# A change to a kernel

A Trainium2 kernel in raw Bass. Each change is traced through the code before it is run; then its result is given, and at the end why.

## The inputs

From the reference program:

~~~python
kernel_name = 'mk_adaln_d1_jaxref_r8_71baa8'
_drawn_inputs = setup_inputs
def setup_inputs(seed: int=0):
    np.random.seed(seed)
    _w = jnp.asarray
    def _L0_attn_setup():
        import jax, jax.numpy as jnp
        import numpy as np
        HIDDEN = 256
        KEY = 256
        EPS = 1e-05
        key = jax.random.key(seed)
        k1, k2, k3 = jax.random.split(key, 3)
        B, S = (4, 256)
        x = jax.random.normal(k1, (B, S, HIDDEN), dtype=jnp.float32)
        bq = 1.0 / np.sqrt(HIDDEN)
        qkv = jax.random.uniform(k2, (HIDDEN, KEY * 3), minval=-bq, maxval=bq, dtype=jnp.float32)
        bo = 1.0 / np.sqrt(KEY)
        o_proj = jax.random.uniform(k3, (KEY, HIDDEN), minval=-bo, maxval=bo, dtype=jnp.float32)
        gamma = jnp.ones((HIDDEN,), dtype=jnp.float32)
        beta = jnp.zeros((HIDDEN,), dtype=jnp.float32)
        return {'x': x, 'qkv': qkv, 'o_proj': o_proj, 'gamma': gamma, 'beta': beta}
    _L0_attn_in = _L0_attn_setup()
    def _L0_ffn_setup():
        import jax, jax.numpy as jnp
        import numpy as np
        TOP_K = 4
        key = jax.random.key(seed)
        ks = jax.random.split(key, 8)
        B, S, D, E, H, HS = (2, 256, 256, 16, 128, 512)
        scaled = lambda k, shape, fan: jax.random.normal(k, shape, jnp.float32) * fan ** (-0.5)
        return {'x': jax.random.normal(ks[0], (B, S, D), jnp.float32), 'w_router': scaled(ks[1], (D, E), D), 'we1': scaled(ks[2], (E, D, H), D), 'we3': scaled(ks[3], (E, D, H), D), 'we2': scaled(ks[4], (E, H, D), H), 'ws1': scaled(ks[5], (D, HS), D), 'ws3': scaled(ks[6], (D, HS), D), 'ws2': scaled(ks[7], (HS, D), HS)}
    _L0_ffn_in = _L0_ffn_setup()
    _L0_c = _w((lambda *s: np.random.randn(*s).astype(np.float32) * 0.05)(2, 256))
    _L0_wmod = _w((lambda *s: np.random.randn(*s).astype(np.float32) * 0.05)(256, 6 * 256) * 256 ** (-0.5))
    _d = {'L0_attn_x': _L0_attn_in['x'], 'L0_attn_qkv': _L0_attn_in['qkv'], 'L0_attn_o_proj': _L0_attn_in['o_proj'], 'L0_attn_gamma': _L0_attn_in['gamma'], 'L0_attn_beta': _L0_attn_in['beta'], 'L0_ffn_w_router': _L0_ffn_in['w_router'], 'L0_ffn_we1': _L0_ffn_in['we1'], 'L0_ffn_we3': _L0_ffn_in['we3'], 'L0_ffn_we2': _L0_ffn_in['we2'], 'L0_ffn_ws1': _L0_ffn_in['ws1'], 'L0_ffn_ws3': _L0_ffn_in['ws3'], 'L0_ffn_ws2': _L0_ffn_in['ws2'], 'L0_c': _L0_c, 'L0_wmod': _L0_wmod}
    _x0 = _d['L0_attn_x']
    _d['L0_attn_x'] = jax.random.normal(jax.random.fold_in(jax.random.key(seed), 1), (2, 1024, 256), dtype=_x0.dtype)
    del _x0
    return _d
def setup_inputs(seed=0):
    import zlib
    import numpy as np
    out = dict(_drawn_inputs(seed))
    spreads = {'L0_attn_gamma': (1.0, 0.6), 'L0_attn_beta': (0.0, 0.8)}
    factors = {'L0_attn_qkv': 5.127,
     'L0_attn_o_proj': 5.288,
     'L0_ffn_w_router': 3.585,
     'L0_ffn_we1': 3.366,
     'L0_ffn_we3': 3.273,
     'L0_ffn_we2': 3.227,
     'L0_ffn_ws1': 7.321,
     'L0_ffn_ws3': 6.899,
     'L0_ffn_ws2': 6.845}
    for name, (base, spread) in spreads.items():
        noise = np.random.default_rng([zlib.crc32(name.encode()), seed]).standard_normal(out[name].shape)
        drawn = base * np.exp(spread * noise) if base else spread * noise
        out[name] = jnp.asarray(drawn.astype(out[name].dtype))
    for name, factor in factors.items():
        out[name] = (out[name] * factor).astype(out[name].dtype)
    return out
~~~

## The kernel

This version passes the check below. Parts that the changes do not touch are left out, as marked.

~~~python
from contextlib import ExitStack
import concourse.bass as bass
from concourse import mybir
F32 = mybir.dt.float32
F32R = mybir.dt.float32r
ALU = mybir.AluOpType
ACT = mybir.ActivationFunctionType
AX = mybir.AxisListType
P = 128
D = 256
DC = D // P
B, S = 2, 1024
T = B * S
NT = S // P
TILES = B * NT
E = 16
TOPK = 4
H = 128
HS = 512
SH = HS // H
EX = SH + E
TB = 512
NB = T // TB
BT = TB // P
EPS = 1e-5
BANK = 512
MASKED = -1e30
GATE_FLOOR = 0.25
W1, W3, W2, WX = 0, D, 2 * D, 3 * D
UN = 4
NG = EX // UN
PEELED = 3
FIRST = -5
LAST = TILES
KEY_SLOTS = NT + 2
SPLIT_MM = 3
EARLY, MID = 11, 16
def slot_of(t):
    return t if t < KEY_SLOTS else t - KEY_SLOTS
def key_runs(first, end):
    runs = []
    for t in range(first, end):
        if runs and slot_of(t) == runs[-1][1] + runs[-1][2]:
            runs[-1][2] += 1
        else:
            runs.append([t - first, slot_of(t), 1])
    return runs
def units_of(t):
    row, i = divmod(t, NT)
    first = row * UNITS + (i if i < BT else BT + 2 * (i - BT))
    return [(first + n // BT, n, min(BT, i + 1 - n)) for n in range(0, i + 1, BT)]
UNITS = BT + 2 * (NT - BT)
PT_RING = 3
ROUTE = NT + 3
def tile_of_unit(u):
    row, v = divmod(u, UNITS)
    return row * NT + (v if v < BT else BT + (v - BT) // 2)
R_SHIFTED = NT + 1
R_ROW = R_SHIFTED + 15
def adaln_block(nc, x, qkv, o_proj, gamma, beta, w_router, we1, we3, we2, ws1, ws3, ws2, c_in, wmod, out):
    cw_dram = nc.dram_tensor("cw_rows", (EX, T), F32, kind="Internal").ap()
    ctx = ExitStack()
    with ctx:
        def sb(name, shape, dt=F32):
            return ctx.enter_context(nc.sbuf_tensor(name, shape, dt))
        def sem(name):
            return ctx.enter_context(nc.semaphore(name))
        w_raw = sb("w_raw", [P, EX, WX])
        h2T_hi = sb("h2T_hi", [P, DC, T], F32R)
        h2T_lo = sb("h2T_lo", [P, DC, T], F32R)
        x1 = sb("x1", [P, B * NT, D])
# ... lines 72 to 77 left out
        wr_hi = sb("wr_hi", [P, DC, P], F32R)
        wr_lo = sb("wr_lo", [P, DC, P], F32R)
        logits = sb("logits", [P, TILES, E])
        cols = sb("cols", [P, 4, DC])
        silu_c = sb("silu_c", [P, B, DC])
        minus_half = sb("minus_half", [P, 1])
        eps = sb("eps", [P, 1])
        bn = sb("bn", [P, 3, 4, 6])
        mv = sb("mv", [P, 3, 4, 2])
        veps = sb("veps", [P, 3, 4])
        rstd = sb("rstd", [P, 3, 4])
        shift = sb("shift", [P, 3, 4])
        negmax = sb("negmax", [P, 4])
        rowsum = sb("rowsum", [P, 4])
        rinv = sb("rinv", [P, 4])
        rpool = sb("rpool", [P, 17408], F32R)
        def r_part(at, n):
            return rpool[:, at:at + n]
        KS = KEY_SLOTS * P
        V_HI, Q_HI, V_LO, Q_LO = 0, KEY_SLOTS * D, KEY_SLOTS * D + 2 * D, 2 * KEY_SLOTS * D + 2 * D
# ... lines 98 to 109 left out
        def vq(v0, q0, t):
            at = v0 + slot_of(t) * D
            apart = q0 + t % 2 * D - at
            return r_part(at, 2 * apart).rearrange("p (two x) -> p two x", two=2)[:, :, 0:D]
# ... lines 114 to 116 left out
        G_HI, G_LO = V_HI + (NT - 2) * D, V_LO + (NT - 2) * D
# ... lines 118 to 120 left out
        def f_part(at, n):
            return fpool[:, at:at + n]
# ... lines 123 to 125 left out
        logitsT = fpool[0:E, 2048:2048 + S]
# ... lines 127 to 144 left out
        h2f = stage[:, 2048:2560].rearrange("p (s c t) -> p s c t", s=2, c=DC)
# ... lines 146 to 152 left out
        need = rt[:, 704:712].rearrange("p (t e) -> p t e", e=1)
        total = rt[:, 712:720].rearrange("p (t e) -> p t e", e=1)
        ps = ctx.enter_context(nc.psum_tensor("ps", [P, 8, BANK], F32))
        X0, Y0, Y1, TR = 4, 6, 7, 6
        def score_banks(t):
            return ps[:, 2 * (t % 2):2 * (t % 2) + 2, :].rearrange("p b n -> p (b n)")[:, 0:(t % NT + 1) * P]
        def pv_bank(t):
            return 2 * (t % 2) + 1 if t < TILES - 1 else Y1
        s_ld_c, s_ld_cols, s_ld_qkv, s_ld_o, s_ld_wr = (sem(n) for n in (
            "ld_c", "ld_cols", "ld_qkv", "ld_o", "ld_wr"))
        s_ld_wmod = [sem(f"ld_wmod{n}") for n in range(3)]
        s_ld_w = sem("ld_w_early")
        s_ld_w2 = sem("ld_w_last")
        s_ld_w3 = sem("ld_w_middle")
# ... lines 167 to 171 left out
        s_const, s_ones, s_siluc, s_silub, s_gt, s_wt_mm, s_wt_a, s_wt_d = (sem(n) for n in (
            "const", "ones", "siluc", "silub", "gate_chain", "wT_mm", "wT_act", "wT_dve"))
        s_mod1_mm, s_ga_mm, s_cols_mm, s_gb_mm = (sem(n) for n in ("mod1_mm", "gate_a_mm", "mod_cols_mm", "gate_b_mm"))
        s_mod1, s_ga_raw, s_ga, s_cols, s_gb_raw = (sem(n) for n in (
            "mod1", "gate_a_raw", "gate_a", "mod_cols", "gate_b_raw"))
        s_gb = sem("gate_b")
        s_wr0 = sem("router_pad_zeroed")
        s_constr, s_wqk_mm, s_wvo_mm, s_wvo_raw, s_wvf = (sem(n) for n in (
            "const_r", "wqk_mm", "wvo_mm", "wvo_raw", "wvo_gated"))
        s_wqk_hi, s_wqk_lo, s_wvo_hi, s_wvo_lo, s_wr_hi, s_wr_lo = (sem(n) for n in (
            "wqk_hi", "wqk_lo", "wvo_hi", "wvo_lo", "router_w_hi", "router_w_lo"))
        tl = {n: sem("t_" + n) for n in (
            "bn1", "stat1", "u", "h", "bn2", "stat2", "xlo", "negmax", "vqlo", "ptlo", "rinv", "x1", "bn3", "stat3",
            "hlo",
# ... lines 186 to 188 left out
        def done(eng, stage_, t):
            if t >= 0:
                eng.wait_ge(tl[stage_], t + 1)
        s_lgT_mm, s_lgT, s_lg_mm, s_lg = (sem(n) for n in ("logitsT_mm", "logitsT", "logits_mm", "logits_evac"))
# ... lines 193 to 200 left out
        def load_weights(eng, first, end, sem_):
            for c in range(DC):
                rows = slice(c * P, (c + 1) * P)
                for w, at in ((we1, W1), (we3, W3)):
                    eng.dma_start(w_raw[:, first:end, at + c * P:at + (c + 1) * P],
                                  w[first - SH:end - SH, rows, :].rearrange("e p h -> p e h")).then_inc(sem_, 16)
            eng.dma_start(w_raw[:, first:end, W2:WX],
                          we2[first - SH:end - SH].rearrange("e p d -> p e d")).then_inc(sem_, 16)
# ... lines 209 to 213 left out
            def token_tile(t):
                done(sp, "resid", t - 4)
                sp.dma_start(x_in[:, t % 4, :], x_t[t // NT, t % NT]).then_inc(s_x[t % 4], 16)
# ... lines 217 to 247 left out
            def weights(b, e, k, n):
                if not (isinstance(n, int) and n < 2):
                    sp.wait_ge(s_g, n - 2 + 1)
                row = cw_dram[e:e + 1, :] if isinstance(e, int) else cw_dram[bass.ds(e, 1), :]
                cut = row[:, b * TB:(b + 1) * TB] if isinstance(b, int) else row[:, bass.ds(b * TB, TB)]
                sp.dma_start(cwb[:, k % 2, :], cut.broadcast_to((P, TB))).then_inc(s_cwb[k % 2], 16)
            def store(b):
                sp.wait_ge(s_final, b + 1)
                dst = out_t[b] if isinstance(b, int) else out_t[bass.ds(b, 1)].rearrange("a p t d -> (a p) t d")
                sp.dma_start(dst, y_out).then_inc(s_out, 16)
            def group(b, g):
                for k in range(UN):
                    e = g * UN + k
                    weights(b, e, k, b * EX + e)
# ... lines 262 to 298 left out
        def _(pool):
# ... lines 300 to 310 left out
            def inverse_std(n, t, read_by):
                v, r = veps[:, n - 1, t % 4:t % 4 + 1], rstd[:, n - 1, t % 4:t % 4 + 1]
                done(pool, f"stat{n}", t)
                nc.gpsimd.tensor_tensor(v, mv[:, n - 1, t % 4, 1:2], eps[:], ALU.add).then_inc(tl[f"eps{n}"], 1)
                done(pool, f"eps{n}", t)
                done(pool, read_by, t - 4)
                nc.gpsimd.tensor_tensor(r, v, minus_half[:], ALU.pow).then_inc(tl[f"rstd{n}"], 1)
            def mean_shift(n, t):
                done(pool, f"rstd{n}", t)
                nc.gpsimd.tensor_scalar(shift[:, n - 1, t % 4:t % 4 + 1], mv[:, n - 1, t % 4, 0:1],
                                        rstd[:, n - 1, t % 4:t % 4 + 1], -1.0, ALU.mult, ALU.mult
                                        ).then_inc(tl[f"shift{n}"], 1)
            def norm_of_h(t):
                inverse_std(2, t, "xn")
                mean_shift(2, t)
            def residual(t):
                done(pool, "h", t)
                if t % NT == 0:
                    pool.wait_ge(s_ga, t // NT + 1)
                nc.gpsimd.tensor_tensor(x1[:, t, :], h[:, t % 2, :], mod[:, t // NT, 2 * D:3 * D], ALU.mult
                                        ).then_inc(tl["rmul"], 1)
                done(pool, "rmul", t)
                nc.gpsimd.tensor_tensor(x1[:, t, :], x1[:, t, :], x_in[:, t % 4, :], ALU.add
                                        ).then_inc(tl["resid"], 1)
            def norm2(t):
                inverse_std(3, t, "z2")
                mean_shift(3, t)
                done(pool, "shift3", t)
                done(pool, "h2T", t - 2)
                nc.gpsimd.tensor_scalar(z2[:, t % 2, :], x1[:, t, :], rstd[:, 2, t % 4:t % 4 + 1],
                                        shift[:, 2, t % 4:t % 4 + 1], ALU.mult, ALU.add).then_inc(tl["z2"], 1)
            def split_lo(e, k, n):
                pool.wait_ge(s_whi, n + 1)
                src = w_raw[:, e, :] if isinstance(e, int) else w_raw[:, bass.ds(e, 1), :].rearrange("p a w -> p (a w)")
                pool.nop(nofuse=True)
                nc.gpsimd.tensor_tensor(w_lo[k], src, w_hi[k].bitcast(F32), ALU.subtract
                                        ).then_inc(s_wlo, 1)
# ... lines 348 to 364 left out
            def finish(b):
                pool.wait_ge(s_gated, b + 1)
                x1_b = (x1[:, b * BT:(b + 1) * BT, :] if isinstance(b, int)
                        else x1[:, bass.ds(b * BT, BT), :])
                pool.nop(nofuse=True)
                nc.gpsimd.tensor_tensor(y_out, y_out, x1_b, ALU.add).then_inc(s_final, 1)
            def group(b, g, static=False, last=False):
                for k in range(UN):
                    e = g * UN + k + 2
                    if static and e >= EX:
                        if not last:
                            split_lo(e - EX, (k + 2) % UN, b * EX + e)
                    else:
                        split_lo(e, (k + 2) % UN, b * EX + e)
            def rest(b, first=1, last=False):
                with pool.Fori(first, NG - 1) as g:
                    group(b, g)
                group(b, NG - 1, static=True, last=last)
# ... lines 383 to 395 left out
            nc.gpsimd.tensor_tensor(y_out[:, 0:BT // 2, :], y_out[:, 0:BT // 2, :],
                                    x1[:, TILES - BT:TILES - BT // 2, :], ALU.add).then_inc(s_final_half[0], 1)
        @block.scalar
        def _(act):
            for n, sem_ in enumerate(s_ld_wmod):
                act.dma_start(wmod_sb[:, :, 2 * n * D:2 * (n + 1) * D],
                              wmod[:, 2 * n * D:2 * (n + 1) * D].rearrange("(c p) n -> p c n", p=P)).then_inc(sem_, 16)
                if n == 1:
                    act.dma_start(o_sb, o_proj.rearrange("(c p) n -> p c n", p=P)).then_inc(s_ld_o, 16)
            act.wait_ge(s_const, 4)
            nc.scalar.activation(silu_c[:, 0, 0:1], eps[:], ACT.Silu).then_inc(s_siluc, 1)
            act.wait_ge(s_ld_c, 16)
            act.wait_ge(s_siluc, 1)
            nc.scalar.activation(silu_c[:], cols[:, 2:4, :], ACT.Silu).then_inc(s_siluc, 1)
            act.wait_ge(s_const, 7)
            nc.scalar.activation(ident_r[:], ident[:], ACT.Copy).then_inc(s_constr, 1)
            nc.scalar.activation(mask_r[:], mask_raw, ACT.Copy).then_inc(s_constr, 1)
            act.wait_ge(s_wt_mm, 1)
            nc.scalar.activation(wT_sb[:, 0, :, :], ps[:, 6, :].rearrange("p (k c) -> p k c", k=DC), ACT.Copy
# ... lines 415 to 419 left out
            nc.scalar.activation(wqk_hi, ps[:, 6, :].rearrange("p (c d) -> p c d", c=DC), ACT.Copy,
                                 scale=D ** -0.5).then_inc(s_wqk_hi, 1)
            def wvo_copy():
                act.wait_ge(s_wvo_mm, 1)
                nc.scalar.activation(wT_sb[:, 2, :, :], ps[:, 7, :].rearrange("p (c d) -> p c d", c=DC), ACT.Copy
                                     ).then_inc(s_wvo_raw, 1)
            def wvo_split(b):
                act.wait_ge(s_wvf, b + 1)
                nc.scalar.activation(wvo_hi[:, b, :, :], wT_sb[:, b, :, :], ACT.Copy).then_inc(s_wvo_hi, 1)
            def gate_a_copy():
                act.wait_ge(s_ga_mm, 2)
                nc.scalar.activation(mod[:, 1, 2 * D:3 * D], ps[:, 3, 0:D], ACT.Copy).then_inc(s_ga_raw, 1)
            def gate_b_copy():
                act.wait_ge(s_gb_mm, 2)
                nc.scalar.activation(gate_b[:, 0:NB:2, :], ps[:, 5, :].rearrange("p (b d) -> p b d", b=B), ACT.Copy
                                     ).then_inc(s_gb_raw, 1)
            def router_weights():
                act.wait_ge(s_ld_wr, 16)
                nc.scalar.activation(wr_hi[:], wr_raw, ACT.Copy).then_inc(s_wr_hi, 1)
            def split_hi(e, k, n):
                if not (isinstance(n, int) and n < UN):
                    act.wait_ge(s_y, n - UN + 1)
                src = w_raw[:, e, :] if isinstance(e, int) else w_raw[:, bass.ds(e, 1), :].rearrange("p a w -> p (a w)")
                nc.scalar.activation(w_hi[k], src, ACT.Copy).then_inc(s_whi, 1)
            def silu_step(k, n):
                act.wait_ge(s_ab, n + 1)
                if not (isinstance(n, int) and n < 2):
                    act.wait_ge(s_glo, n - 2 + 1)
                else:
                    done(act, "resid", TILES - 1)
                nc.scalar.activation(act_g[:, k % 2, :], ps[:, 2 * (k % 2), :], ACT.Silu).then_inc(s_silu, 1)
            setup_part = {-2: [wvo_copy], -1: [gate_a_copy], 2: [gate_b_copy, lambda: wvo_split(1)],
                          3: [router_weights]}
            def router_exp(row):
                act.wait_ge(s_rt, row * R_ROW + R_SHIFTED)
                nc.scalar.activation(cw, cw, ACT.Exp).then_inc(s_rexp, 1)
            def cw_evac(row):
                act.wait_ge(s_cwT_mm, row + 1)
                nc.scalar.activation(cwT, ps[0:E, TR:TR + 2, :].rearrange("p b n -> p (b n)"), ACT.Copy
                                     ).then_inc(s_cwT, 1)
            def norm2_hi(t):
                done(act, "h2T", t)
                done(act, "hlo", t - 2)
                if t == 0:
                    act.wait_ge(s_cols, 1)
                for c in range(DC):
                    last = nc.scalar.activation(h2f[:, t % 2, c, :], ps[:, Y0, c * P:(c + 1) * P], ACT.Identity,
                                                scale=mod_cols[:, t // NT, 1, c:c + 1],
                                                bias=mod_cols[:, t // NT, 0, c:c + 1])
                last.then_inc(tl["h2f"], 1)
                done(act, "h2f", t)
                nc.scalar.activation(h2T_hi[:, :, t * P:(t + 1) * P], h2f[:, t % 2, :, :], ACT.Copy
                                     ).then_inc(tl["hhi"], 1)
            for s in range(FIRST, LAST + 1):
# ... lines 474 to 513 left out
                if 0 <= t < TILES:
# ... lines 515 to 518 left out
                    nc.scalar.activation(vq(V_HI, Q_HI, t), ps[:, Y1, :].rearrange("p (two x) -> p two x", two=2),
                                         ACT.Copy).then_inc(tl["vqhi"], 1)
                if s == -2:
                    wvo_split(0)
# ... lines 523 to 525 left out
                    done(act, "xT", t - 2)
                    nc.scalar.activation(xn[:, t % 2, :], h[:, t % 2, :], ACT.Identity,
                                         scale=rstd[:, 1, t % 4:t % 4 + 1], bias=shift[:, 1, t % 4:t % 4 + 1]
                                         ).then_inc(tl["xn"], 1)
                if 0 <= s - 2 < TILES:
                    norm2_hi(s - 2)
                if s == ROUTE:
                    act.wait_ge(s_lgT_mm, 1)
                    nc.scalar.activation(logitsT.rearrange("p (b n) -> p b n", n=BANK), ps[0:E, 1:4:2, :], ACT.Copy
                                         ).then_inc(s_lgT, 1)
                if s == ROUTE + 2:
                    router_exp(0)
                if s == LAST - 2:
                    act.wait_ge(s_ld_w, 10 * 16)
                    done(act, "vqlo", TILES - 1)
                    split_hi(0, 0, 0)
                    split_hi(1, 1, 1)
                if s == LAST - 1:
                    split_hi(2, 2, 2)
                    split_hi(3, 3, 3)
                    nc.scalar.activation(silu_c[:, 0, 0:1], eps[:], ACT.Silu).then_inc(s_siluc, 1)
            def g_hi_step(k, n):
                act.wait_ge(s_g, n + 1)
                if not (isinstance(n, int) and n < 2):
                    act.wait_ge(s_y, n - 2 + 1)
                nc.scalar.activation(g_hi[:, k % 2, :], act_g[:, k % 2, :], ACT.Copy).then_inc(s_ghi, 1)
            def evac(b):
                act.wait_ge(s_y, b * EX + EX)
                if not (isinstance(b, int) and b == 0):
                    act.wait_ge(s_yT_mm, b)
                nc.scalar.activation(yT[:, 0, :], ps[:, 4, :], ACT.Copy).then_inc(s_ya, 1)
            def group(b, g, static=False, evac_of=None, last=False):
                for k in range(UN):
                    n = b * EX + (g * UN + k)
                    silu_step(k, n)
                    e = g * UN + k + 2
                    if static and e >= EX:
                        if not last:
                            split_hi(e - EX, (k + 2) % UN, n + 2)
                    else:
                        split_hi(e, (k + 2) % UN, n + 2)
                    if k == 1 and evac_of is not None:
                        evac(evac_of)
                    g_hi_step(k, n)
            def rest(b, first=1, last=False):
                with act.Fori(first, NG - 1) as g:
                    group(b, g)
                group(b, NG - 1, static=True, last=last)
            def logits_row1():
                act.wait_ge(s_lgT_mm, 2)
                act.wait_ge(s_cwst, 16)
                nc.scalar.activation(logitsT, ps[0:E, TR:TR + 2, :].rearrange("p b n -> p (b n)"), ACT.Copy
                                     ).then_inc(s_lgT, 1)
            between = {(0, 2): lambda: norm2_hi(TILES - 1), (0, 3): logits_row1, (1, 2): lambda: router_exp(1),
                       (2, 1): lambda: cw_evac(1)}
            for g in range(PEELED):
# ... lines 582 to 599 left out
            rest(NB - 1, last=True)
            evac(NB - 1)
        @block.vector
        def _(dve):
            nc.vector.memset(silu_b, 1.0).then_inc(s_ones, 1)
            dve.wait_ge(s_ones, 1)
            dve.wait_ge(s_siluc, 2)
            for b in range(B):
                for c in range(DC):
                    nc.vector.tensor_scalar(silu_b[:, b, c, :], silu_b[:, b, c, :], silu_c[:, b, c:c + 1], None,
                                            ALU.mult).then_inc(s_silub, 1)
            dve.wait_ge(s_wt_mm, 2)
            nc.vector.tensor_copy(wT_sb[:, 1, :, :], ps[:, 7, :].rearrange("p (k c) -> p k c", k=DC)
                                  ).then_inc(s_wt_d, 1)
            def modulation1(b):
                dve.wait_ge(s_mod1_mm, b + 1)
                nc.vector.tensor_copy(mod[:, b, 0:D], ps[:, b, 0:D]).then_inc(s_mod1, 1)
                nc.vector.tensor_scalar(mod[:, b, D:2 * D], ps[:, b, D:2 * D], 1.0, None, ALU.add
                                        ).then_inc(s_mod1, 1)
            gates = [0]
            def gate(dst, src, tmp):
                def then(ins):
                    gates[0] += 1
                    ins.then_inc(s_gt, 1)
# ... lines 624 to 632 left out
            def gate_a(b):
                dst = mod[:, b, 2 * D:3 * D]
                if b == 0:
                    dve.wait_ge(s_ga_mm, 1)
                    gate(dst, ps[:, 2, 0:D], gate_tmp).then_inc(s_ga, 1)
                else:
                    dve.wait_ge(s_ga_raw, 1)
                    dve.wait_ge(s_ga, 1)
                    gate(dst, dst, gate_tmp).then_inc(s_ga, 1)
            def wqk_split():
                dve.wait_ge(s_wqk_hi, 1)
                nc.vector.scalar_tensor_tensor(out=wqk_lo, in0=ps[:, 6, :].rearrange("p (c d) -> p c d", c=DC),
                                               scalar=D ** -0.5, in1=wqk_hi.bitcast(F32), op0=ALU.mult,
                                               op1=ALU.subtract).then_inc(s_wqk_lo, 1)
            def wvo_gate(b):
                dve.wait_ge(s_wvo_raw, 1)
                dve.wait_ge(s_ga, b + 1)
                for c in range(DC):
                    last = nc.vector.tensor_tensor(wT_sb[:, b, c, :], wT_sb[:, 2, c, :], mod[:, b, 2 * D:3 * D],
                                                   ALU.mult)
                last.then_inc(s_wvf, 1)
            def wvo_split(b):
                dve.wait_ge(s_wvo_hi, b + 1)
                nc.vector.tensor_tensor(wvo_lo[:, b, :, :], wT_sb[:, b, :, :], wvo_hi[:, b, :, :].bitcast(F32),
                                        ALU.subtract).then_inc(s_wvo_lo, 1)
            def modulation2():
                dve.wait_ge(s_cols_mm, 1)
                for half in range(2):
                    for c in range(DC):
                        src = ps[:, 4, (half * DC + c) * B:(half * DC + c + 1) * B]
                        last = nc.vector.tensor_scalar(mod_cols[:, :, half, c], src, float(half), None, ALU.add)
                last.then_inc(s_cols, 1)
            def gate_b_chain():
                dve.wait_ge(s_gb_raw, 1)
                one, two = gate_b[:, 0:NB:2, :], gate_b[:, 1:NB:2, :]
                gate(one, one, two).then_inc(s_gb, 1)
                dve.wait_ge(s_gb, 1)
                nc.vector.tensor_copy(two, one).then_inc(s_gb, 1)
            def router_weights():
                dve.wait_ge(s_wr_hi, 1)
                nc.vector.tensor_tensor(wr_lo[:], wr_raw, wr_hi[:].bitcast(F32), ALU.subtract).then_inc(s_wr_lo, 1)
            setup_part = {-4: [lambda: modulation1(0)], -3: [wqk_split, lambda: gate_a(0), lambda: wvo_gate(0)],
                          0: [lambda: modulation1(1)], 1: [modulation2], 3: [lambda: wvo_split(1)],
                          4: [router_weights]}
            def stats(n, src, t):
                done(dve, f"stat{n}", t - 4)
                nc.vector.bn_stats(bn[:, n - 1, t % 4, :], src).then_inc(tl[f"bn{n}"], 1)
            def stats_end(n, t, *read_by):
                done(dve, f"bn{n}", t)
                for stage_ in read_by:
                    done(dve, stage_, t - 4)
                nc.vector.bn_aggr(mv[:, n - 1, t % 4, :], bn[:, n - 1, t % 4, :]).then_inc(tl[f"stat{n}"], 1)
            def x_lo(t):
                at = slot_of(t) * P
                done(dve, "xhi", t)
                nc.vector.tensor_tensor(xnT_lo[:, :, at:at + P], xf[:, t % 2, :, :],
                                        xnT_hi[:, :, at:at + P].bitcast(F32), ALU.subtract).then_inc(tl["xlo"], 1)
            def vq_lo(t):
                done(dve, "vqhi", t)
                nc.vector.tensor_tensor(vq(V_LO, Q_LO, t), ps[:, Y1, :].rearrange("p (two x) -> p two x", two=2),
                                        vq(V_HI, Q_HI, t).bitcast(F32), ALU.subtract).then_inc(tl["vqlo"], 1)
            def norm2_lo(t):
                done(dve, "hhi", t)
                nc.vector.tensor_tensor(h2T_lo[:, :, t * P:(t + 1) * P], h2f[:, t % 2, :, :],
                                        h2T_hi[:, :, t * P:(t + 1) * P].bitcast(F32), ALU.subtract
                                        ).then_inc(tl["hlo"], 1)
            chain = [0]
            def link(ins):
                chain[0] += 1
                ins.then_inc(s_rt, 1)
            def settle():
                dve.wait_ge(s_rt, chain[0])
            full = (P, NT, E)
            def route_top(row):
                lg = logits[:, row * NT:(row + 1) * NT, :]
                dve.wait_ge(s_lg_mm, row + 1)
                nc.vector.tensor_copy(lg, ps[:, Y0, 0:NT * E].rearrange("p (t e) -> p t e", e=E)).then_inc(s_lg, 1)
                dve.wait_ge(s_lg, row + 1)
                for t in range(NT):
                    link(nc.vector.max(top8[:, t, :], lg[:, t, :]))
                settle()
                dve.wait_ge(s_cwT_mm, row)
                link(nc.vector.tensor_tensor(cw, lg, top8[:, :, 0:1].broadcast_to(full), ALU.subtract))
                assert chain[0] == row * R_ROW + R_SHIFTED
# ... lines 717 to 764 left out
            for s in range(FIRST, LAST + 1):
# ... lines 766 to 821 left out
                    step(0, 0, 1, lambda: norm2_lo(TILES - 2))
                t = s - 1
                if 0 <= t < TILES:
                    done(dve, "rinv", t)
                    done(dve, "resid", t)
                    done(dve, "pv", t)
                    nc.vector.scalar_tensor_tensor(out=x1[:, t, :], in0=ps[:, pv_bank(t), 0:D],
                                                   scalar=rinv[:, t % 4:t % 4 + 1], in1=x1[:, t, :],
                                                   op0=ALU.mult, op1=ALU.add).then_inc(tl["x1"], 1)
                if 0 <= c < TILES:
                    stats_end(2, c, "shift2")
                if 0 <= t < TILES:
                    done(dve, "x1", t)
                    stats(3, x1[:, t, :], t)
                if 0 <= s - 2 < TILES and s < LAST:
                    norm2_lo(s - 2)
                if 0 <= t < TILES:
                    stats_end(3, t, "shift3")
                if s == 0:
                    gate_a(1)
                if s == 1:
                    wvo_gate(1)
                if s == ROUTE + 1:
                    route_top(0)
                if s == ROUTE + 2:
                    route_select(0)
                if s == ROUTE + 3:
                    route_weights(0)
            def evac(b):
                dve.wait_ge(s_y, b * EX + EX)
                if not (isinstance(b, int) and b == 0):
                    dve.wait_ge(s_yT_mm, b)
                nc.vector.tensor_copy(yT[:, 1, :], ps[:, 5, :]).then_inc(s_yd, 1)
            def gated(b):
                dve.wait_ge(s_yT_mm, b + 1)
                if not (isinstance(b, int) and b == 0):
                    dve.wait_ge(s_out, b * 16)
                g_b = gate_b[:, b:b + 1, :] if isinstance(b, int) else gate_b[:, bass.ds(b, 1), :]
                nc.vector.tensor_tensor(y_out, ps[:, TR:TR + 2, :].rearrange("p k (t d) -> p (k t) d", d=D),
                                        g_b.broadcast_to((P, BT, D)), ALU.mult).then_inc(s_gated, 1)
            def group(b, g, evac_of=None):
                for k in range(UN):
                    between = (lambda: evac(evac_of)) if k == 1 and evac_of is not None else None
                    step(k, b * EX + (g * UN + k), b * (EX // 2) + (g * 2 + (k // 2 + 1)), between)
            def rest(b, first=1):
                with dve.Fori(first, NG) as g:
                    group(b, g)
# ... lines 869 to 898 left out
        def _(pe):
            def split3(dst, w, x_, first, last):
                nc.tensor.matmul(dst, w[0], x_[0], start=first, stop=False)
                nc.tensor.matmul(dst, w[0], x_[1], start=False, stop=False)
                return nc.tensor.matmul(dst, w[1], x_[0], start=False, stop=last)
            def modulation(dst, n0, n1, b):
                for c in range(DC):
                    last = nc.tensor.matmul(dst, silu_b[:, b, c, :], wmod_sb[:, c, n0:n1], start=(c == 0),
                                            stop=(c == DC - 1))
                return last
# ... lines 909 to 934 left out
            last.then_inc(s_wvo_mm, 1)
            def modulation1():
                pe.wait_ge(s_silub, 4)
                modulation(ps[:, 1, :], 0, 2 * D, 1).then_inc(s_mod1_mm, 1)
            def gate_a():
                modulation(ps[:, 3, 0:D], 2 * D, 3 * D, 1).then_inc(s_ga_mm, 1)
            def modulation2():
                pe.wait_ge(s_ld_wmod[2], 16)
                for half in range(2):
                    for m in range(DC):
                        n0 = (3 + half) * D + m * P
                        for c in range(DC):
                            last = nc.tensor.matmul(ps[:, 4, (half * DC + m) * B:(half * DC + m + 1) * B],
                                                    wmod_sb[:, c, n0:n0 + P], silu_c[:, :, c],
                                                    start=(c == 0), stop=(c == DC - 1))
                last.then_inc(s_cols_mm, 1)
            def gate_b(b):
                modulation(ps[:, 5, b * D:(b + 1) * D], 5 * D, 6 * D, b).then_inc(s_gb_mm, 1)
            setup_part = {-1: [modulation1, gate_a, modulation2], 0: [lambda: gate_b(0)], 1: [lambda: gate_b(1)]}
            def transpose_back(t):
                done(pe, "z2", t)
                done(pe, "xf", min(t + 4, TILES - 1))
                done(pe, "h2f", t - 1)
                for c in range(DC):
                    last = nc.tensor.transpose(ps[:, Y0, c * P:(c + 1) * P], z2[:, t % 2, c * P:(c + 1) * P],
                                               ident[:])
                last.then_inc(tl["h2T"], 1)
            def logits_product(row, banks):
                done(pe, "hlo", (row + 1) * NT - 1)
                pe.wait_ge(s_wr_lo, 1)
                for half in range(S // TB):
                    tok = slice(row * S + half * TB, row * S + (half + 1) * TB)
                    for c in range(DC):
                        last = split3(ps[:, banks[half], :], (wr_hi[:, c, :], wr_lo[:, c, :]),
                                      (h2T_hi[:, c, tok], h2T_lo[:, c, tok]), c == 0, c == DC - 1)
                last.then_inc(s_lgT_mm, 1)
            def logits_back(row):
                pe.wait_ge(s_lgT, row + 1)
                for t in range(NT):
                    last = nc.tensor.transpose(ps[:, Y0, t * E:(t + 1) * E], logitsT[:, t * P:(t + 1) * P],
                                               ident[0:E, 0:E])
                last.then_inc(s_lg_mm, 1)
            def cw_rows(row):
                if row == 0:
                    done(pe, "h2f", TILES - 4)
                    done(pe, "vqlo", TILES - 1)
                pe.wait_ge(s_rt, (row + 1) * R_ROW)
                for t in range(NT):
                    last = nc.tensor.transpose(ps[0:E, TR + t // BT, (t % BT) * P:(t % BT + 1) * P], cw[:, t, :],
                                               ident[:])
                last.then_inc(s_cwT_mm, 1)
            def gate_up(b, k, n):
                pe.wait_ge(s_wlo, n + 1)
                if not (isinstance(n, int) and n < 2):
                    pe.wait_ge(s_up, n - 2 + 1)
                elif n == 1:
                    done(pe, "exp", TILES - 1)
                tok = slice(b * TB, (b + 1) * TB) if isinstance(b, int) else bass.ds(b * TB, TB)
                for bank, at_ in ((2 * (k % 2), W1), (2 * (k % 2) + 1, W3)):
                    if at_ == W3 and isinstance(n, int) and n == 0:
                        done(pe, "x1", TILES - 2)
                    for c in range(DC):
                        cols_ = slice(at_ + c * P, at_ + (c + 1) * P)
                        last = split3(ps[:, bank, :], (w_hi[k][:, cols_], w_lo[k][:, cols_]),
                                      (h2T_hi[:, c, tok], h2T_lo[:, c, tok]), c == 0, c == DC - 1)
                last.then_inc(s_ab, 1)
            for s in range(FIRST, LAST + 1):
# ... lines 1002 to 1010 left out
                    for u, first, n in units_of(t):
                        done(pe, "ptlo", u - 2)
                        for j in range(n):
                            last = nc.tensor.transpose(ps[:, X0 + u % 2, j * P:(j + 1) * P],
                                                       probs[:, t % 2, (first + j) * P:(first + j + 1) * P], ident[:])
                        last.then_inc(tl["pT"], 1)
                t = s
                if 0 <= t < TILES:
                    done(pe, "vqlo", t)
                    done(pe, "exp", t - 2)
                    if t == 0:
                        pe.wait_ge(s_constr, 2)
                        pe.wait_ge(s_mod1, 2)
                    if t == 1:
                        pe.wait_ge(s_ga, 1)
                    if t == NT + BT:
                        pe.wait_ge(s_lgT, 1)
                    row0, i = t // NT * NT, t % NT
                    for first in range(0, i + 1, BT):
                        end = min(first + BT, i + 1)
                        dst = ps[:, 2 * (t % 2) + first // BT, :]
                        own = end == i + 1
                        if first > 0:
# ... lines 1034 to 1078 left out
                if s == LAST:
                    gate_up(0, 1, 1)
                    transpose_back(s - 2)
                t = s - 1
                if 0 <= t < TILES:
                    done(pe, "x1", t - 2)
                    if t == 0:
                        pe.wait_ge(s_mod1, 4)
                    if t == 1:
                        pe.wait_ge(s_ga_raw, 1)
                    row0, i = t // NT * NT, t % NT
                    for u, first, n in units_of(t):
                        done(pe, "ptlo", u)
                        for j in range(n):
                            slot = slot_of(row0 + first + j)
                            last = split3(ps[:, pv_bank(t), 0:D],
                                          [m[:, u % PT_RING, j * P:(j + 1) * P] for m in (pT_hi, pT_lo)],
                                          [m[:, slot, :] for m in (v_hi, v_lo)],
                                          first + j == 0, first + j == i)
                    last.then_inc(tl["pv"], 1)
                if s == LAST - 1:
                    pe.wait_ge(s_cwT, 1)
                    transpose_back(s - 2)
                    done(pe, "exp", TILES - 2)
                    gate_up(0, 0, 0)
                if s == ROUTE:
                    done(pe, "x1", s - 1)
                    logits_product(0, (1, 3))
                if s == ROUTE + 1:
                    done(pe, "h2f", s - 2)
                    logits_back(0)
            def down(k, n, first=False, final=False, drained=None):
                pe.wait_ge(s_glo, n + 1)
                if drained is not None:
                    pe.wait_ge(s_ya, drained)
                    pe.wait_ge(s_yd, drained)
                for c in range(DC):
                    cols_ = slice(W2 + c * P, W2 + (c + 1) * P)
                    last = split3(ps[:, 4 + c, :], (w_hi[k][:, cols_], w_lo[k][:, cols_]),
                                  (g_hi[:, k % 2, :], g_lo[:, k % 2, :]), first, final)
                last.then_inc(s_y, 1)
            def turn_back(b):
                pe.wait_ge(s_ya, b + 1)
                pe.wait_ge(s_yd, b + 1)
                if not (isinstance(b, int) and b == 0):
                    pe.wait_ge(s_gated, b)
                for j in range(BT):
                    for c in range(DC):
                        last = nc.tensor.transpose(
                            ps[:, TR + j // 2, (j % 2) * D + c * P:(j % 2) * D + (c + 1) * P],
                            yT[:, c, j * P:(j + 1) * P], ident[:])
                    if (isinstance(b, int) and b == NB - 1 and j == 1) or j == BT - 1:
                        last.then_inc(s_yT_mm, 1)
            def head(b, before):
                for k in range(UN):
                    n = b * EX + k
                    gate_up(b, k, n)
                    if k >= 2:
                        down(k - 2, n - 2, first=(k == 2), drained=before + 1)
                    else:
                        down(k + 2, n - 2, final=(k == 1))
                turn_back(before)
            def rest(b, first=1):
                with pe.Fori(first, NG) as g:
                    for k in range(UN):
                        n = b * EX + (g * UN + k)
                        gate_up(b, k, n)
                        down((k + 2) % UN, n - 2)
            def logits_row1():
                pe.wait_ge(s_cwT, 1)
                logits_product(1, (TR, TR + 1))
            after_down = {(0, 2): lambda: transpose_back(TILES - 1), (0, 3): logits_row1,
                          (1, 0): lambda: logits_back(1), (2, 0): lambda: cw_rows(1)}
            for g in range(PEELED):
                for k in range(UN):
                    n = g * UN + k
                    if n >= 2:
# ... lines 1156 to 1169 left out
_INS = ['L0_attn_x', 'L0_attn_qkv', 'L0_attn_o_proj', 'L0_attn_gamma', 'L0_attn_beta', 'L0_ffn_w_router',
        'L0_ffn_we1', 'L0_ffn_we3', 'L0_ffn_we2', 'L0_ffn_ws1', 'L0_ffn_ws3', 'L0_ffn_ws2', 'L0_c', 'L0_wmod']
_OUTS = [((B, S, D), 'float32')]
def kernel(**inputs):
# ... lines 1174 to 1179 left out
    for name in _INS:
        a = _np.ascontiguousarray(inputs[name])
        arrays[f"in_{name}_dram"] = a
        args.append(nc.dram_tensor(f"in_{name}_dram", a.shape, _mybir.dt.from_np(a.dtype), kind="ExternalInput").ap())
    for i, (shape, dtype) in enumerate(_OUTS):
        dt = _mybir.dt.from_np(_np.dtype(dtype))
        args.append(nc.dram_tensor(f"out_{i}_dram", shape, dt, kind="ExternalOutput").ap())
# ... lines 1187 to 1190 left out
~~~

## The check

Each version is built for the chip and then run in the instruction-level simulator with its race detector on. The run must end, and the outputs must be finite and agree with the reference within bounds. A version can fail by a data race, a semaphore race, a deadlock, NaN or inf, wrong values, a read of memory that it has not written, or a refusal by the build. The simulator fills memory that was never written with NaN and refuses most reads of bytes that still belong to an earlier tile. The race detector takes semaphore waits and drains, with what follows from them, as order. Queue order serves between TensorE's matmuls and transposes, except in the row-tile case below; on another engine it does not order a compute instruction's write after an earlier compute instruction's read, whatever the distance. It also counts as data races, when nothing orders them, two engines on one PSUM bank and 32-partition quadrant, reads included; two matmuls from different row tiles of one tiling mode into one bank and quadrant; and two Pool instructions in which different Q7 cores both read or both write the same 16 partitions, the cores being counted from each operand's start partition. A wait on an engine's compute instruction covers its earlier compute instructions. Most reads of SBUF or PSUM bytes last written under another tensor's name are refused, padding included.

## Change 1, to the kernel above

~~~diff
--- before.py
+++ after.py
@@ -82,6 +82,7 @@
         silu_c = sb("silu_c", [P, B, DC])
         minus_half = sb("minus_half", [P, 1])
         eps = sb("eps", [P, 1])
+        table_out = sb("table_out", [P, 1])
         bn = sb("bn", [P, 3, 4, 6])
         mv = sb("mv", [P, 3, 4, 2])
         veps = sb("veps", [P, 3, 4])
@@ -156,8 +157,12 @@
         X0, Y0, Y1, TR = 4, 6, 7, 6
         def score_banks(t):
             return ps[:, 2 * (t % 2):2 * (t % 2) + 2, :].rearrange("p b n -> p (b n)")[:, 0:(t % NT + 1) * P]
-        def pv_bank(t):
-            return 2 * (t % 2) + 1 if t < TILES - 1 else Y1
+        def pv_out(t):
+            if t == TILES - 1:
+                return ps[:, Y1, 0:D]
+            if NT <= t < NT + 2:
+                return ps[:, 2 * (t % 2), BANK - D:BANK]
+            return ps[:, 2 * (t % 2) + 1, 0:D]
         s_ld_c, s_ld_cols, s_ld_qkv, s_ld_o, s_ld_wr = (sem(n) for n in (
             "ld_c", "ld_cols", "ld_qkv", "ld_o", "ld_wr"))
         s_ld_wmod = [sem(f"ld_wmod{n}") for n in range(3)]
@@ -176,6 +181,7 @@
             "mod1", "gate_a_raw", "gate_a", "mod_cols", "gate_b_raw"))
         s_gb = sem("gate_b")
         s_wr0 = sem("router_pad_zeroed")
+        s_table = sem("act_table")
         s_constr, s_wqk_mm, s_wvo_mm, s_wvo_raw, s_wvf = (sem(n) for n in (
             "const_r", "wqk_mm", "wvo_mm", "wvo_raw", "wvo_gated"))
         s_wqk_hi, s_wqk_lo, s_wvo_hi, s_wvo_lo, s_wr_hi, s_wr_lo = (sem(n) for n in (
@@ -402,10 +408,15 @@
                               wmod[:, 2 * n * D:2 * (n + 1) * D].rearrange("(c p) n -> p c n", p=P)).then_inc(sem_, 16)
                 if n == 1:
                     act.dma_start(o_sb, o_proj.rearrange("(c p) n -> p c n", p=P)).then_inc(s_ld_o, 16)
-            act.wait_ge(s_const, 4)
-            nc.scalar.activation(silu_c[:, 0, 0:1], eps[:], ACT.Silu).then_inc(s_siluc, 1)
+            tables = [0]
+            def load_table(func):
+                act.wait_ge(s_const, 4)
+                if tables[0]:
+                    act.wait_ge(s_table, tables[0])
+                nc.scalar.activation(table_out[:], eps[:], func).then_inc(s_table, 1)
+                tables[0] += 1
+            load_table(ACT.Silu)
             act.wait_ge(s_ld_c, 16)
-            act.wait_ge(s_siluc, 1)
             nc.scalar.activation(silu_c[:], cols[:, 2:4, :], ACT.Silu).then_inc(s_siluc, 1)
             act.wait_ge(s_const, 7)
             nc.scalar.activation(ident_r[:], ident[:], ACT.Copy).then_inc(s_constr, 1)
@@ -448,8 +459,8 @@
                 else:
                     done(act, "resid", TILES - 1)
                 nc.scalar.activation(act_g[:, k % 2, :], ps[:, 2 * (k % 2), :], ACT.Silu).then_inc(s_silu, 1)
-            setup_part = {-2: [wvo_copy], -1: [gate_a_copy], 2: [gate_b_copy, lambda: wvo_split(1)],
-                          3: [router_weights]}
+            setup_part = {-2: [wvo_copy], -1: [gate_a_copy, lambda: load_table(ACT.Exp)], 2: [gate_b_copy],
+                          3: [lambda: wvo_split(1), router_weights]}
             def router_exp(row):
                 act.wait_ge(s_rt, row * R_ROW + R_SHIFTED)
                 nc.scalar.activation(cw, cw, ACT.Exp).then_inc(s_rexp, 1)
@@ -529,9 +540,10 @@
                                          ).then_inc(tl["xn"], 1)
                 if 0 <= s - 2 < TILES:
                     norm2_hi(s - 2)
-                if s == ROUTE:
-                    act.wait_ge(s_lgT_mm, 1)
-                    nc.scalar.activation(logitsT.rearrange("p (b n) -> p b n", n=BANK), ps[0:E, 1:4:2, :], ACT.Copy
+                if ROUTE - 1 <= s <= ROUTE:
+                    half = s - (ROUTE - 1)
+                    act.wait_ge(s_lgT_mm, half + 1)
+                    nc.scalar.activation(logitsT[:, half * TB:(half + 1) * TB], ps[0:E, 2 * half + 1, :], ACT.Copy
                                          ).then_inc(s_lgT, 1)
                 if s == ROUTE + 2:
                     router_exp(0)
@@ -543,7 +555,7 @@
                 if s == LAST - 1:
                     split_hi(2, 2, 2)
                     split_hi(3, 3, 3)
-                    nc.scalar.activation(silu_c[:, 0, 0:1], eps[:], ACT.Silu).then_inc(s_siluc, 1)
+                    load_table(ACT.Silu)
             def g_hi_step(k, n):
                 act.wait_ge(s_g, n + 1)
                 if not (isinstance(n, int) and n < 2):
@@ -572,7 +584,7 @@
                     group(b, g)
                 group(b, NG - 1, static=True, last=last)
             def logits_row1():
-                act.wait_ge(s_lgT_mm, 2)
+                act.wait_ge(s_lgT_mm, 4)
                 act.wait_ge(s_cwst, 16)
                 nc.scalar.activation(logitsT, ps[0:E, TR:TR + 2, :].rearrange("p b n -> p (b n)"), ACT.Copy
                                      ).then_inc(s_lgT, 1)
@@ -603,7 +615,7 @@
         def _(dve):
             nc.vector.memset(silu_b, 1.0).then_inc(s_ones, 1)
             dve.wait_ge(s_ones, 1)
-            dve.wait_ge(s_siluc, 2)
+            dve.wait_ge(s_siluc, 1)
             for b in range(B):
                 for c in range(DC):
                     nc.vector.tensor_scalar(silu_b[:, b, c, :], silu_b[:, b, c, :], silu_c[:, b, c:c + 1], None,
@@ -672,8 +684,8 @@
                 dve.wait_ge(s_wr_hi, 1)
                 nc.vector.tensor_tensor(wr_lo[:], wr_raw, wr_hi[:].bitcast(F32), ALU.subtract).then_inc(s_wr_lo, 1)
             setup_part = {-4: [lambda: modulation1(0)], -3: [wqk_split, lambda: gate_a(0), lambda: wvo_gate(0)],
-                          0: [lambda: modulation1(1)], 1: [modulation2], 3: [lambda: wvo_split(1)],
-                          4: [router_weights]}
+                          -1: [modulation2], 4: [lambda: wvo_split(1)], 5: [router_weights]}
+            setup_late = {0: [lambda: modulation1(1)], 1: [lambda: gate_a(1)], 2: [lambda: wvo_gate(1)]}
             def stats(n, src, t):
                 done(dve, f"stat{n}", t - 4)
                 nc.vector.bn_stats(bn[:, n - 1, t % 4, :], src).then_inc(tl[f"bn{n}"], 1)
@@ -825,7 +837,7 @@
                     done(dve, "rinv", t)
                     done(dve, "resid", t)
                     done(dve, "pv", t)
-                    nc.vector.scalar_tensor_tensor(out=x1[:, t, :], in0=ps[:, pv_bank(t), 0:D],
+                    nc.vector.scalar_tensor_tensor(out=x1[:, t, :], in0=pv_out(t),
                                                    scalar=rinv[:, t % 4:t % 4 + 1], in1=x1[:, t, :],
                                                    op0=ALU.mult, op1=ALU.add).then_inc(tl["x1"], 1)
                 if 0 <= c < TILES:
@@ -837,10 +849,8 @@
                     norm2_lo(s - 2)
                 if 0 <= t < TILES:
                     stats_end(3, t, "shift3")
-                if s == 0:
-                    gate_a(1)
-                if s == 1:
-                    wvo_gate(1)
+                for part in setup_late.get(s, ()):
+                    part()
                 if s == ROUTE + 1:
                     route_top(0)
                 if s == ROUTE + 2:
@@ -959,17 +969,16 @@
                     last = nc.tensor.transpose(ps[:, Y0, c * P:(c + 1) * P], z2[:, t % 2, c * P:(c + 1) * P],
                                                ident[:])
                 last.then_inc(tl["h2T"], 1)
-            def logits_product(row, banks):
-                done(pe, "hlo", (row + 1) * NT - 1)
+            def logits_half(row, half, bank):
                 pe.wait_ge(s_wr_lo, 1)
-                for half in range(S // TB):
-                    tok = slice(row * S + half * TB, row * S + (half + 1) * TB)
-                    for c in range(DC):
-                        last = split3(ps[:, banks[half], :], (wr_hi[:, c, :], wr_lo[:, c, :]),
-                                      (h2T_hi[:, c, tok], h2T_lo[:, c, tok]), c == 0, c == DC - 1)
+                done(pe, "hlo", row * NT + (half + 1) * BT - 1)
+                tok = slice(row * S + half * TB, row * S + (half + 1) * TB)
+                for c in range(DC):
+                    last = split3(ps[:, bank, :], (wr_hi[:, c, :], wr_lo[:, c, :]),
+                                  (h2T_hi[:, c, tok], h2T_lo[:, c, tok]), c == 0, c == DC - 1)
                 last.then_inc(s_lgT_mm, 1)
             def logits_back(row):
-                pe.wait_ge(s_lgT, row + 1)
+                pe.wait_ge(s_lgT, 2 + row)
                 for t in range(NT):
                     last = nc.tensor.transpose(ps[:, Y0, t * E:(t + 1) * E], logitsT[:, t * P:(t + 1) * P],
                                                ident[0:E, 0:E])
@@ -1014,6 +1023,10 @@
                             last = nc.tensor.transpose(ps[:, X0 + u % 2, j * P:(j + 1) * P],
                                                        probs[:, t % 2, (first + j) * P:(first + j + 1) * P], ident[:])
                         last.then_inc(tl["pT"], 1)
+                if ROUTE - 1 <= s <= ROUTE:
+                    half = s - (ROUTE - 1)
+                    done(pe, "x1", NT - 2 + half)
+                    logits_half(0, half, 2 * half + 1)
                 t = s
                 if 0 <= t < TILES:
                     done(pe, "vqlo", t)
@@ -1023,8 +1036,8 @@
                         pe.wait_ge(s_mod1, 2)
                     if t == 1:
                         pe.wait_ge(s_ga, 1)
-                    if t == NT + BT:
-                        pe.wait_ge(s_lgT, 1)
+                    if NT + 2 <= t < NT + 4:
+                        done(pe, "x1", t - 2)
                     row0, i = t // NT * NT, t % NT
                     for first in range(0, i + 1, BT):
                         end = min(first + BT, i + 1)
@@ -1082,6 +1095,8 @@
                 t = s - 1
                 if 0 <= t < TILES:
                     done(pe, "x1", t - 2)
+                    if ROUTE - 1 <= t <= ROUTE:
+                        pe.wait_ge(s_lgT, t - ROUTE + 2)
                     if t == 0:
                         pe.wait_ge(s_mod1, 4)
                     if t == 1:
@@ -1091,7 +1106,7 @@
                         done(pe, "ptlo", u)
                         for j in range(n):
                             slot = slot_of(row0 + first + j)
-                            last = split3(ps[:, pv_bank(t), 0:D],
+                            last = split3(pv_out(t),
                                           [m[:, u % PT_RING, j * P:(j + 1) * P] for m in (pT_hi, pT_lo)],
                                           [m[:, slot, :] for m in (v_hi, v_lo)],
                                           first + j == 0, first + j == i)
@@ -1101,9 +1116,6 @@
                     transpose_back(s - 2)
                     done(pe, "exp", TILES - 2)
                     gate_up(0, 0, 0)
-                if s == ROUTE:
-                    done(pe, "x1", s - 1)
-                    logits_product(0, (1, 3))
                 if s == ROUTE + 1:
                     done(pe, "h2f", s - 2)
                     logits_back(0)
@@ -1146,7 +1158,8 @@
                         down((k + 2) % UN, n - 2)
             def logits_row1():
                 pe.wait_ge(s_cwT, 1)
-                logits_product(1, (TR, TR + 1))
+                for half in range(2):
+                    logits_half(1, half, TR + half)
             after_down = {(0, 2): lambda: transpose_back(TILES - 1), (0, 3): logits_row1,
                           (1, 0): lambda: logits_back(1), (2, 0): lambda: cw_rows(1)}
             for g in range(PEELED):
~~~

### Trace

1. Hunks in order.
 - `table_out` [P,1] and semaphore `s_table` are new.
 - `pv_bank` becomes `pv_out`: t=8 and 9 go to columns 256:512 of banks 0 and 2, t=15 to bank 7, the rest to bank 2*(t%2)+1 as before.
 - `load_table` replaces the two dummy Silu writes to `silu_c`. An Exp load is added at s=-1. `s_siluc` now counts 1 in all, and DVE waits 1.
 - ACT `wvo_split(1)` moves from s=2 to s=3.
 - Row 0 logits leave in two halves at s=10 and 11 (banks 1 and 3), with two `s_lgT` increments. `logits_row1` waits 4.
 - DVE: `modulation2` moves 1 to -1, `wvo_split(1)` 3 to 4, `router_weights` 4 to 5. `modulation1(1)`, `gate_a(1)` and `wvo_gate(1)` go to the ends of s=0, 1, 2.
 - PE: `logits_half`, `logits_back` waiting 2+row, new x1 waits for t=10 and 11, new `s_lgT` waits before pv(10) and pv(11). The waits at t==12 and the block at s==ROUTE go.

2. Table loads. Is `table_out` written twice without order? The first load finds `tables[0]` = 0 and does not wait on `s_table`. The Exp load waits 1 and the last Silu load waits 2, and each previous load incremented once. The source `eps` is covered by `act.wait_ge(s_const, 4)`, the same count as the old dummy. Nobody reads `table_out`, so no unwritten bytes are met. [P,1] fp32 in SBUF is legal for ACT. Closed by `act.wait_ge(s_table, tables[0])`.

3. `silu_c`. Only the real Silu increments `s_siluc`, to 1, and DVE waits 1 before reading it. PE reads `silu_c` in `modulation2`, after `modulation1` waited `s_silub` 4, which follows that read. A left-out wait for `s_siluc` 2 would hang; no printed line has one.

4. pv(8) against scores in bank 0. At s=8 scores(8) fill columns 0:128 of bank 0. At s=9 PE writes scores(9) to bank 2 columns 0:256, then pv(8) to bank 0 columns 256:512. Could ACT still be reading scores(8)? pv(8) waits `done(pe, "ptlo", u)`; that split comes from transposes of `probs`, made by exp(8), and exp needs the row maximum. All score readers are therefore finished. The Trainium skill's PSUM page says `first_mm` clears the bits of the whole bank and quadrants it writes. Is an open group lost? scores(8) is complete and consumed, and i=0 gives one key tile, so no other group opens in bank 0 meanwhile. Closed.

5. scores(10) cover columns 0:384 of bank 0, overlapping pv(8) at 256:384. DVE reads pv(8) in x1(8) at s=9. PE now does `done(pe, "x1", t - 2)` with t=10, which is x1(8). For t=11, scores cover 512 columns of bank 2 and the wait is x1(9), the reader of pv(9). Both come before the first matmul, so overlap and bank conflict are closed.
 Does the wait cycle? x1(8) stands in DVE's s=9 part and needs pv(8), issued by PE at s=9, rinv(8) and resid(8). The latter needs `s_ga` 2, now from the end of DVE s=1. Nothing printed there needs scores(10).

6. Logits half 0 at s=10, bank 1. Earlier users are scores(6) (896 columns, banks 0 and 1) and pv(6). `done(pe, "x1", NT - 2 + half)` waits x1(6), which follows pv(6), which follows exp(6). pv(8) has moved away, and scores(8) and (10) stay in bank 0. Half 1 at s=11 in bank 3 waits x1(7): scores(7) and pv(7) are read; pv(9) is in bank 2 and scores(11) end at column 512, still bank 2. The inputs: hlo(3), then hlo(7), and `s_wr_lo` 1. hlo(7) is DVE s=9. No deadlock.

7. Return of banks 1 and 3. ACT at s=10 waits `s_lgT_mm` 1 and reads bank 1; at s=11 it waits 2 and reads bank 3. pv(10), PE s=11, waits `s_lgT` t-ROUTE+2 = 1; pv(11), s=12, waits 2. In each case the PE producer precedes the ACT consumer, which precedes the PE wait, without a cycle.
 The removed `t == NT + BT` wait on `s_lgT` 1 is now subsumed: pv(10) waited for it earlier on PE. The removed x1(10) wait at s=11 raises a question: what keeps scores(12) in bank 1 off pv(10) while DVE reads it? The same need exists for t=4 (pv(2)) and t=13 (pv(11)) with no printed wait before the branch `if first > 0:`, whose body is left out. The inference is that a general wait sits there; it cannot be confirmed from printed lines.

8. Counts. `s_lgT_mm`: row 0 gives 1 and 2, row 1 gives 3 and 4; ACT waits 1, 2, 4. `s_lgT`: 1, 2, then 3 for row 1; `logits_back` waits 2 and 3. All agree. Row 1 halves wait hlo(11) and hlo(15), and use banks 6 and 7 as before. The halves of `logitsT` are disjoint columns 0:512 and 512:1024. ACT's earlier writing at s=10 follows PE's waits on x1(6) and `s_wr_lo`, so earlier DVE and PE work is ordered; who else shares those fpool columns is left out.

9. Moved setup. `modulation1(1)` now ends s=0, giving `s_mod1` 4; pv(0) in bank 1 waits 4 at PE s=1, and that pv already needs later DVE work (ptlo), so no new cycle. `gate_a(1)` at s=1 works on `mod`, copied by ACT at s=-1, so bank 3 is free by `s_ga_raw`. `wvo_gate(1)` at s=2 precedes ACT's split at s=3, and DVE's low part at s=4. Tile 8 needs it only around s=7 or 8. `router_weights` on DVE at s=5 follows ACT's at s=3, ahead of the logits at s=10.

10. `modulation2` on DVE at s=-1 waits `s_cols_mm` 1 from PE's s=-1 setup. Could PE's setup wait for DVE work after this point? The placements are left out. ACT's `gate_a_copy` at s=-1 already waits on the same PE setup list, which speaks weakly for safety. Bank 4 is read earlier than before, which only loosens later users.
 `wT_sb`, `wr_raw` and `gate_tmp` live one step longer; who may reuse their bytes is left out.

11. Weighing. Every traced bank, count and wait agrees. The riskiest new access is pv(8) and pv(9) inside score banks, closed by `done(pe, "x1", t - 2)` for t=10 and 11 together with ptlo. Remaining doubt is in step 10 (a stall or reused bytes) and the unseen branch of step 7. The forecast is a pass.

Verdict before the run: it passes the check (chance of passing: 77 in 100).

### Result

The version failed with a data race.

~~~text
PsumBankConflict: PSUM bank conflict (core 0): PE WRITE(ps) and the earlier Activation READ(ps) both use PSUM bank 6, partitions 0-31, and nothing orders them: the earlier instruction is Activation instruction #199 and engine PE is only synchronized with Activation instructions through #196.
Prior Instruction I-1649 : ACT Activation out=[dt.float32@w_raw_set+10880:[[15360, 128], [1, 128]]] in=[dt.float32@ps_set+3200:[[4096, 128], [1, 128]], dt.float32@mod_cols_set+5:[[8, 128], [1, 1]], dt.float32@mod_cols_set+7:[[8, 128], [1, 1]], 0] func=ActivationFunctionType.Identity  update:S[t_h2f]++1
Current Instruction I-4678 :  PE Matmult wait:S[t_hlo]>=12 out=[dt.float32@ps_set+3072:[[4096, 128], [1, 512]]] in=[dt.float32r@h2T_hi_set+1024:[[4096, 128], [1, 512]], dt.float32r@wr_hi_set:[[256, 128], [1, 128]]] start_tensor_calc=True stop_tensor_calc=False tile_size=(128, 128) tile_position=(0, 0) 
~~~

## Trying a fix

The current instruction is a PE matmul with `t_hlo` >= 12, writing `ps` at 3072 = 6 * `BANK`: the first product of `logits_half(1, 0, TR)`, since 1 * `NT` + `BT` - 1 = 11. The prior one, ACT #199, reads 3200, the second chunk of bank 6, in `norm2_hi(TILES - 1)`. `transpose_back(TILES - 1)` fills that bank at (0, 2), because `Y0` and `TR` are both 6; `logits_row1` follows at (0, 3). The old `logits_product` waited for hlo(15), which follows both reads through h2f(15) and hhi(15). `done(pe, "hlo", row * NT + (half + 1) * BT - 1)` gives half 0 only hlo(11). Step 8 took the banks as unchanged. The repair must order bank 6's last reader before half 0. Waiting in `logits_row1` restores the old order and leaves row 0 alone, whose banks have x1(6) and x1(7) waits.

~~~diff
--- before.py
+++ after.py
@@ -1159,4 +1159,5 @@
             def logits_row1():
                 pe.wait_ge(s_cwT, 1)
+                done(pe, "hlo", TILES - 1)
                 for half in range(2):
                     logits_half(1, half, TR + half)
~~~

hlo(15) follows hhi(15) on ACT and so both reads of bank 6, while half 1 already waited for it; bank 7 stays covered. No count changes. The transposes it depends on were issued at (0, 2), and ACT and DVE reach hlo(15) without row 1's logits, so no cycle appears. What remains is a second fault hidden behind the first, perhaps in left-out lines on shared bytes; that seems unlikely, as the run reached the expert phase. Chance of passing: 90 in 100.

The patched version passed the check.

The run confirms that waiting for hlo(15) before row 1's first half clears the race and hangs nothing; the patched version was not run on a chip. It cures the fault but adds more order than needed: h2f(15) alone releases the bank. It gives up overlap of half 0 with the hi and lo split of tile 15. That DVE reaches hlo(15) without row 1's logits rested on left-out lines.

## Why change 1 failed

The check counts as a data race any accesses by two engines to one PSUM bank and 32-partition quadrant that nothing orders, reads included. Before the change, the hlo(15) wait in `logits_product` protected both halves through hhi(15) and h2f(15). The Trainium skill's PSUM page says a chip raises `PSUM_COLLISION` and can return wrong reads on overlap; the matmul could also overwrite tile 15 before it is read. Whether they overlap in time was not run.

The trace in hindsight. Step 8 went wrong: "Row 1 halves wait hlo(11) and hlo(15), and use banks 6 and 7 as before." Both numbers were right, but it was assumed that only the token inputs depended on the old hlo(15) wait. The banks' last users were not asked for in row 1, although step 6 did so for row 0.

The printed code shows them: `X0, Y0, Y1, TR = 4, 6, 7, 6`, and `after_down` with `transpose_back(TILES - 1)` just before `logits_row1`. The wait in `transpose_back`, `done(pe, "h2f", t - 1)`, reaches only h2f(14), and `s_cwT` 1 concerns row 0's `cw_evac`.

Step 11's claim that every traced bank agreed falls with it. Its riskiest access, pv(8) and pv(9), is not the one reported, and the patched version keeps those lines.

To carry over. When one wait before several matmuls is split into narrower waits per part, list what else the old wait ordered, above all the last reader of each destination PSUM bank, and check under every alias of the bank number that each part is still ordered after the last reader of its own bank. That order may come from the part's own wait or from an earlier wait on the same engine.
